# A change to a kernel

A Trainium2 kernel in raw Bass for eight cores. Each change is traced through the code before it is run; then its result is given, and at the end why.

## The inputs

From the reference program:

~~~python
kernel_name = 'mk_seq_postln_d2_jaxref_r8_3ec474'
~~~

The reference program's inputs, by name, type and shape, before any split over the cores:

~~~text
L0_attn_x: float32 [2, 1024, 128]
L0_attn_Wq: float32 [128, 128]
L0_attn_Wk: float32 [128, 128]
L0_attn_Wv: float32 [128, 128]
L0_attn_Wo: float32 [128, 128]
L0_attn_bo: float32 [128]
L0_ffn_q_w: float32 [128, 128]
L0_ffn_q_b: float32 [128]
L0_ffn_k_w: float32 [128, 64]
L0_ffn_k_b: float32 [64]
L0_ffn_v_w: float32 [128, 64]
L0_ffn_v_b: float32 [64]
L0_ffn_o_w: float32 [128, 128]
L0_ffn_o_b: float32 [128]
L0_ffn_router_w: float32 [128, 8]
L0_ffn_router_b: float32 [8]
L0_ffn_w1: float32 [8, 128, 256]
L0_ffn_b1: float32 [8, 256]
L0_ffn_w2: float32 [8, 256, 128]
L0_ffn_b2: float32 [8, 128]
L1_attn_Wq: float32 [16, 128, 64]
L1_attn_Wk: float32 [16, 128, 64]
L1_attn_Wv: float32 [16, 128, 64]
L1_attn_proj_w: float32 [128, 1024]
L1_attn_proj_b: float32 [128]
L1_ffn_gate_w: float32 [14, 128]
L1_ffn_w1: float32 [14, 128, 256]
L1_ffn_b1: float32 [14, 256]
L1_ffn_w2: float32 [14, 256, 128]
L1_ffn_b2: float32 [14, 128]
~~~

## The kernel

This version passes the check below. Parts that the changes do not touch are left out, as marked.

~~~python
from contextlib import ExitStack, contextmanager
import concourse.bass as bass
from concourse import mybir
F32 = mybir.dt.float32
F32R = mybir.dt.float32r
BF16 = mybir.dt.bfloat16
ALU = mybir.AluOpType
ACT = mybir.ActivationFunctionType
AX = mybir.AxisListType
P = 128
D = 128
B, S = 2, 1024
CORES = 8
SHARE = CORES // B
OWN = S // SHARE
OC = OWN // P
H = 16
BANK = 512
CB = BANK // P
CH = S // P
NB = S // BANK
G = 4
HG = H // G
HD = D // H
MROW = 0
ONE = HD
E0, E1 = 8, 14
F = 256
FC = F // P
HS = 64
XP = S // H
NP = OWN // XP
EPS = 1e-5
BIG = 1e30
class Phase:
    def __init__(self, nc, tag):
        self.nc, self.tag, self.buffers, self.semaphores = nc, tag, ExitStack(), []
    def sb(self, name, shape, dt=F32):
        return self.buffers.enter_context(self.nc.sbuf_tensor(f"{self.tag}_{name}", shape, dt))
    def sem(self, name):
        self.semaphores.append(self.nc.alloc_semaphore(name=f"{self.tag}_{name}"))
        return self.semaphores[-1]
    @contextmanager
    def block(self):
        with self.buffers:
            with self.nc.Block() as block:
                yield block
            self.nc.clear_and_free_semaphores(self.semaphores)
            self.nc.all_engine_barrier()
class Banks:
    def __init__(self, ph, tensors):
        self.full = [ph.sem(f"bank{i}_full") for i in range(len(tensors))]
        self.free = [ph.sem(f"bank{i}_free") for i in range(len(tensors))]
        self.tensors = tensors
    def place(self, n):
        return n % len(self.tensors), n // len(self.tensors)
    def claim(self, pe, place):
        b, i = place
        if i:
            pe.wait_ge(self.free[b], i)
        return self.tensors[b]
    def filled(self, eng, place):
        b, i = place
        eng.wait_ge(self.full[b], i + 1)
        return self.tensors[b]
    def read(self, eng, place):
        b, i = place
        eng.wait_ge(self.free[b], i + 1)
class Kept:
    def __init__(self, nc, stack):
        def sb(name, shape, dt=F32):
            return stack.enter_context(nc.sbuf_tensor(name, shape, dt))
# ... lines 73 to 84 left out
        self.s_out = nc.alloc_semaphore(name="output_stored")
        self.s_ex1 = nc.alloc_semaphore(name="second_experts_loaded")
        self.psum = stack.enter_context(nc.psum_tensor("psum", [P, 8, BANK], F32))
    def bank(self, i):
        return self.psum[:, i, :]
    def keep_warm(self, pe, times, cols=BANK, bank=7):
        for _ in range(times):
            pe.matmul(self.bank(bank)[:, 0:cols], self.maskq[:, 0:P], self.maskq[:, 0:cols], start=True, stop=True)
    def load_table(self, act, function, i=0):
        act.activation(self.table[:, i:i + 1], self.ident[:, 0:1], function)
class HeadBuffers:
    def __init__(self, nc, stack, later):
        def sb(name, shape, dt=F32):
            return stack.enter_context(nc.sbuf_tensor(name, shape, dt))
# ... lines 99 to 106 left out
        self.own = sb("own_sb", [P, SHARE])
        self.sums = sb("sums_sb", [P, HG])
        self.pack = sb("pack_sb", [P, 32])
        self.rows = sb("rows_sb", [P, 2])
        self.onerow = sb("onerow_sb", [P, 2])
# ... lines 112 to 120 left out
class Load:
    def __init__(self, K, hb, t):
        self.K, self.hb, self.t = K, hb, t
    def place(self, ph):
        self.mf = ph.sb("mask", [P, P])
        self.s_id, self.s_w, self.s_m, self.s_pick, self.s_zero, self.s_clear, self.s_small = (ph.sem(x) for x in (
            "identity", "weights", "masks", "rounded_constants", "zeros", "mask_cleared", "constants"))
        self.s_x = [ph.sem(f"x{n}") for n in range(NB)]
        self.s_t, self.s_xt = ph.sem("transposed"), ph.sem("transposes_out")
    def sync(self, sp):
        K, hb, t = self.K, self.hb, self.t
        xv = t["x"].rearrange("(c p) d -> p c d", p=P)
        sp.dma_start(hb.X[:, 0:CB, :], xv[:, 0:CB, :]).then_inc(self.s_x[0], 16)
        sp.dma_start(K.ident[:], t["ident"]).then_inc(self.s_id, 16)
        sp.dma_start(hb.X[:, CB:, :], xv[:, CB:, :]).then_inc(self.s_x[1], 16)
        for dst, src in [(hb.hw[0][:], t["hw0"]), (hb.hb[0][:], t["hb0"]), (hb.vb[0][:], t["vb0"].partition_broadcast(P))]:
            sp.dma_start(dst, src).then_inc(self.s_w, 16)
        sp.dma_start(self.mf[:], t["mask"]).then_inc(self.s_m, 16)
        small = [(hb.onerow[:], t["onerow"]), (hb.rows[:], t["rows"]), (hb.sums[:], t["sums"]), (hb.pack[:], t["pack"])]
        for dst, src in small:
            sp.dma_start(dst, src).then_inc(self.s_small, 16)
        sp.wait_ge(self.s_small, 16 * len(small))
    def gpsimd(self, pool):
        pool.memset(self.hb.v[:], 0.0).then_inc(self.s_zero, 1)
        pool.wait_ge(self.s_zero, 1)
        pool.memset(self.hb.v[:].rearrange("p c g (j r) -> p (c g j) r", r=32)[:, :, ONE:ONE + 1], 1.0)
        t, rounded = self.t, [(self.hb.pick, "pick"), (self.K.identr, "ident"), (self.hb.sel, "sel")]
        for dst, name in rounded:
            pool.dma_start(dst[:], t[name]).then_inc(self.s_pick, 16)
        K, hb = self.K, self.hb
        pool.wait_ge(self.s_id, 16)
        pool.tensor_copy(K.identb[:], K.ident[:])
        pool.wait_ge(self.s_m, 16)
        pool.wait_ge(self.s_clear, 1)
        pool.tensor_copy(K.maskq[:, BANK - P:], self.mf[:])
        pool.wait_ge(self.s_pick, 16 * len(rounded))
    def vector(self, dve):
        K, hb = self.K, self.hb
        dve.memset(K.maskq[:], 0.0).then_inc(self.s_clear, 1)
        dve.memset(hb.mz[:].bitcast(F32), 0.0)
        dve.memset(hb.rr[:].bitcast(F32), 0.0)
        for n in range(NB):
            dve.wait_ge(self.s_t, n + 1)
            dve.tensor_copy(hb.XT[:, BANK * n:BANK * n + BANK], K.bank(6 + n)).then_inc(self.s_xt, 1)
    def tensor(self, pe):
        K, hb = self.K, self.hb
        pe.wait_ge(self.s_clear, 1)
        K.keep_warm(pe, 7, BANK - P)
        pe.wait_ge(self.s_id, 16)
        for n in range(NB):
            pe.wait_ge(self.s_x[n], 16)
            for c in range(CB):
                last = pe.transpose(K.bank(6 + n)[:, P * c:P * c + P], hb.X[:, CB * n + c, :], K.ident[:])
            last.then_inc(self.s_t, 1)
        pe.wait_ge(self.s_w, 48)
def project_phase(nc, K, hb, tag, layer, queries, load=None):
    ph = Phase(nc, tag)
    banks = Banks(ph, [K.bank(i) for i in range(6)])
    s_hi = ph.sem("hi_made")
    nq = queries.shape[1]
    width = min(BANK, nq)
    units = [(0, BANK * n, BANK) for n in range(NB)] + [(1, a, width) for a in range(0, nq, width)] + \
            [(2, BANK * n, BANK) for n in range(NB)]
    if load:
        load.place(ph)
        units.sort(key=lambda u: u[1])
    weights, bias, vb = hb.hw[layer], hb.hb[layer], hb.vb[layer]
    rounded = [sum(kind < 2 for kind, _, _ in units[:n + 1]) for n in range(len(units))]
    with ph.block() as block:
        if load:
            block.sync(load.sync)
            block.gpsimd(load.gpsimd)
        @block.tensor
        def _(pe):
            if load:
                load.tensor(pe)
            for n, (kind, a, cols) in enumerate(units):
                w = banks.claim(pe, banks.place(n))
                if load:
                    pe.wait_ge(load.s_xt, a // BANK + 1)
                if kind < 2:
                    last = pe.matmul(w[:, 0:cols], weights[:, kind, :], (queries if kind else hb.XT)[:, a:a + cols],
                                     start=True, stop=True)
                else:
                    for c in range(CB):
                        last = pe.matmul(w[:, P * c:P * c + P], hb.XT[:, a + P * c:a + P * c + P],
                                         weights[:, kind, :], start=True, stop=True)
                last.then_inc(banks.full[n % 6], 1)
        @block.scalar
        def _(act):
            if load:
                act.wait_ge(load.s_clear, 1)
                act.activation(K.table[:, 0:1], K.maskq[:, 0:1], ACT.Identity)
                act.wait_ge(load.s_w, 48)
            for n, (kind, a, cols) in enumerate(units):
                if kind < 2:
                    w = banks.filled(act, banks.place(n))
                    act.activation(hb.hi[kind][:, a:a + cols], w[:, 0:cols], ACT.Identity,
                                   bias=bias[:, kind:kind + 1]).then_inc(s_hi, 1)
        @block.vector
        def _(dve):
            if load:
                load.vector(dve)
                dve.wait_ge(load.s_w, 48)
                dve.wait_ge(load.s_zero, 1)
            for n, (kind, a, cols) in enumerate(units):
                w = banks.filled(dve, banks.place(n))
                if kind < 2:
                    dve.wait_ge(s_hi, rounded[n])
                    last = dve.scalar_tensor_tensor(hb.lo[kind][:, a:a + cols], w[:, 0:cols], bias[:, kind:kind + 1],
                                                    hb.hi[kind][:, a:a + cols].bitcast(F32), ALU.add, ALU.subtract)
                else:
                    c = a // P
                    last = dve.tensor_tensor(
                        hb.v[:, c:c + CB].rearrange("p c g (j r) -> p c (g j) r", r=32)[:, :, :, 0:HD],
                        w.rearrange("p (c h r) -> p c h r", c=CB, r=HD),
                        vb[:].rearrange("p (h r) -> p h r", r=HD).unsqueeze(1).broadcast_to([P, CB, H, HD]), ALU.add)
                last.then_inc(banks.free[n % 6], 1)
class Job:
    def __init__(self, g, q0, qw, causal):
        self.g, self.q0, self.qw, self.causal = g, q0, qw, causal
        self.chunks = range((q0 + qw) // P if causal else CH)
        self.halves = range(2 if self.chunks[-1] >= CB else 1)
        self.each = 1 if causal else BANK // qw
        self.panels = [self.chunks[c:c + self.each] for c in range(0, len(self.chunks), self.each)]
        self.units = [(p, j, heads) for p in range(len(self.panels)) for j, heads in ((0, 2), (1, 1), (3, 1))]
        self.maxima = [(c, x, j) for x in self.halves for c in range(qw // P) for j in range(2)]
    def first(self, p):
        return max(0, P * self.panels[p][0] - self.q0) if self.causal else 0
    def width(self, p):
        return self.each * self.qw - self.first(p)
    def on_diagonal(self, p):
        return self.causal and P * self.panels[p][0] >= self.q0
    def keys(self, c, x):
        return min(BANK, self.q0 + P * c + P - BANK * x) if self.causal else BANK
    def diagonal(self, c, x):
        return self.causal and BANK * x + self.keys(c, x) == self.q0 + P * c + P
def attention_steps(jobs, late):
    timed, ready, made = [], [], {}
    vector, after = 0.0, {}
    for n, job in enumerate(jobs):
        if n >= 2:
            vector = max(vector, ready[n - 2])
        if job.g not in made:
            made[job.g] = True
            timed += [(vector - KEYS_AHEAD, ("keys", job.g, 0)), (vector - KEYS_AHEAD + 0.1, ("queries", job.g, 0))]
        before = vector - 1.0
        for i, (c, x, j) in enumerate(job.maxima):
            timed.append((before, ("max", n, i)))
            before, vector = vector, vector + 2 * job.keys(c, x) * VECTOR_NS + VECTOR_FIXED
        timed.append((vector + 0.4, ("top", n, 0)))
        ready.append(vector + 2.0)
    scalar = 0.0
    for n, job in enumerate(jobs):
        scalar = max(scalar, ready[n])
        before = scalar - 0.5
        for i, (p, j, heads) in enumerate(job.units):
            timed.append((before, ("score", n, i)))
            before, scalar = scalar, scalar + heads * job.width(p) * SCALAR_NS + SCALAR_FIXED
            if j + heads == HG:
                timed.append((scalar + (1.6 if job.on_diagonal(p) else 0.7), ("weigh", n, p)))
        timed.append((scalar + 2.6, ("out", n, 0)))
        if n < len(jobs) - late:
            timed += [(scalar + 8.0, ("reciprocal", n, 0)), (scalar + 14.0, ("inverse", n, 0))]
        else:
            timed += [(scalar + at, (kind, n, 0)) for kind, at in (("sums", 3.4), ("spread", 4.2), ("pack", 5.4))]
    return [s for _, s in sorted(timed, key=lambda x: x[0])]
VECTOR_NS, VECTOR_FIXED, SCALAR_NS, SCALAR_FIXED, KEYS_AHEAD = 1.04e-3, 0.15, 0.83e-3, 0.17, 4.0
WORK_STEPS = ("max", "top", "keys", "queries", "inverse", "sums", "spread", "pack")
WORK = 2
TURNS = (0, 1), (2,), (0,), (1, 2), (0,), (2,)
RING, OUTPUTS = 4, 4
def attention_phase(nc, K, hb, tag, jobs, scale, late, ahead=()):
    ph = Phase(nc, tag)
    kp, qp, v, rr = hb.kp, hb.qp, hb.v, hb.rr
    widest = max(job.qw for job in jobs)
    pr = [ph.sb(f"pr{i}", [P, HG, BANK]) for i in range(RING)]
    mx = ph.sb("mx", [P, 2, CB, 2, HG])
    oe = [ph.sb(f"oe{i}", [P, widest]) for i in range(OUTPUTS)]
    inv = [ph.sb(f"inv{i}", [P, widest]) for i in range(2)]
    ct = [ph.sb(f"ct{i}", [P, widest]) for i in range(2)]
    dn = ph.sb("dn", [P, 2, 16])
    rd = ph.sb("rd", [P, 16])
    inverses = [ph.sb(f"inverses{i}", [P, CB * HG]) for i in range(2)]
    rh = ph.sb("rh", [P, 2, 16], F32R)
    banks = Banks(ph, [K.psum[:, 2 * i:2 * i + 2, :] for i in range(WORK)])
    o_ps = K.bank(7)
    s_step = ph.sem("vector_step")
    s_mx = ph.sem("half_maxima")
    s_st, s_p, s_pv, s_oe = (ph.sem(x) for x in ("scores", "exp_done", "weighed", "outputs_read"))
    s_dn, s_rd, s_rr, s_ct = (ph.sem(x) for x in (
        "denominators_spread", "reciprocals", "reciprocals_back", "context"))
    s_ctc = [ph.sem(f"context_packed{i}") for i in range(2)]
    s_ahead, s_sel, s_k = ph.sem("ahead"), ph.sem("masked"), ph.sem("even_keys")
    steps, last = attention_steps(jobs, late), len(jobs) - 1
    work = {s: banks.place(n) for n, s in enumerate(s for s in steps if s[0] in WORK_STEPS)}
    unit_no = {s[1:]: n for n, s in enumerate(s for s in steps if s[0] == "score")}
    keys_no = {s[1]: n for n, s in enumerate(s for s in steps if s[0] == "keys")}
    panel_no = {s[1:]: n for n, s in enumerate(s for s in steps if s[0] == "weigh")}
    unit_banks, user = [], {}
    for at in range(len(unit_no)):
        taken = TURNS[at % len(TURNS)]
        unit_banks.append((taken, max(user.get(b, -1) for b in taken)))
        user.update(dict.fromkeys(taken, at))
    panel_units = {(n, jobs[n].units[i][0]): at + 1 for (n, i), at in unit_no.items()}
    selected = {(n, p): at for at, (n, p) in enumerate(k for k in panel_no if jobs[k[0]].on_diagonal(k[1]))}
    def tile(at, w):
        taken = unit_banks[at][0]
        return K.psum[:, WORK * 2 + taken[0]:WORK * 2 + taken[-1] + 1, 0:w]
    with ph.block() as block:
        @block.sync
        def _(sp):
            for kind, n, i in steps:
                if kind == "out" and n <= last - late:
                    qw = jobs[n].qw
                    sp.wait_ge(s_oe, n + 1)
                    sp.dma_start(dn[:, n % 2, 0:qw // 32],
                                 oe[n % OUTPUTS][ONE::32, 0:qw].rearrange("j (a f) -> j a f", a=32)).then_inc(s_dn, 16)
                if kind == "reciprocal":
                    qw = jobs[n].qw
                    sp.wait_ge(s_rd, n + 1)
                    if n:
                        banks.read(sp, work["inverse", n - 1, 0])
                    for part in range(2):
                        sp.dma_start(rr[ONE + part::32, 0:qw].bitcast(F32).rearrange("j (a f) -> j a f", a=32),
                                     rh[:, part, 0:qw // 32].bitcast(F32)).then_inc(s_rr, 16)
                if kind == "out" and n == 0:
                    for dst, src in ahead:
                        sp.dma_start(dst, src).then_inc(s_ahead, 16)
                if kind == "inverse":
                    job = jobs[n]
                    sp.wait_ge(s_ct, n + 1)
                    for j in range(HG):
                        sp.dma_start(hb.ctc[HD * (HG * job.g + j):HD * (HG * job.g + j + 1), job.q0:job.q0 + job.qw],
                                     ct[n % 2][32 * j:32 * j + HD, 0:job.qw]).then_inc(s_ctc[n % 2], 16)
            for i in range(2):
                sp.wait_ge(s_ctc[i], 16 * HG * len(jobs[i:last - late + 1:2]))
            if ahead:
                sp.wait_ge(s_ahead, 16 * len(ahead))
        @block.gpsimd
        def _(pool):
            zero = pool.to_reg(0.0)
            for s in steps:
                kind, n, i = s
                if kind == "weigh" and jobs[n].on_diagonal(i):
                    a = jobs[n].first(i)
                    x = pr[panel_no[n, i] % RING][:, :, a:a + P]
                    pool.wait_ge(s_p, panel_units[n, i])
                    pool.affine_select(x, x, [[0, HG], [1, P]], ALU.is_ge, zero, base=0,
                                       channel_multiplier=-1).then_inc(s_sel, 1)
                if kind == "inverse":
                    job = jobs[n]
                    banks.read(pool, work[s])
                    if n >= 2:
                        pool.wait_ge(s_ctc[n % 2], 16 * HG * (n // 2))
                    pool.tensor_tensor(ct[n % 2][:, 0:job.qw], oe[n % OUTPUTS][:, 0:job.qw], inv[n % 2][:, 0:job.qw],
                                       ALU.mult).then_inc(s_ct, 1)
        @block.scalar
        def _(act):
            K.load_table(act, ACT.Exp)
            for s in steps:
                kind, n, i = s
                if kind == "keys":
                    w = banks.filled(act, work[s])
                    act.activation(kp[:, 0, n, :].rearrange("p (x k) -> p x k", x=NB), w, ACT.Identity,
                                   bias=hb.onerow[:, 0:1], scale=hb.rows[:, 0:1]).then_inc(s_k, 1)
                if kind == "top":
                    job, w = jobs[n], banks.filled(act, work[s])
                    act.activation(qp[:, job.g, job.q0:job.q0 + job.qw], w[:, 0, 0:job.qw], ACT.Copy)\
                       .then_inc(banks.free[work[s][0]], 1)
                if kind == "score":
                    job = jobs[n]
                    p, j, heads = job.units[i]
                    at, a, w = unit_no[n, i], job.first(p), job.width(p)
                    act.wait_ge(s_st, at + 1)
                    if panel_no[n, p] >= RING:
                        act.wait_ge(s_pv, panel_no[n, p] - RING + 1)
                    act.activation(pr[panel_no[n, p] % RING][:, j:j + 2 * heads - 1:2, a:a + w], tile(at, w), ACT.Exp,
                                   scale=scale).then_inc(s_p, 1)
                if kind == "out":
                    act.wait_ge(s_pv, panel_no[n, len(jobs[n].panels) - 1] + 1)
                    if n >= OUTPUTS:
                        act.wait_ge(s_ct, n - OUTPUTS + 1)
                    act.activation(oe[n % OUTPUTS][:, 0:jobs[n].qw], o_ps[:, 0:jobs[n].qw], ACT.Copy).then_inc(s_oe, 1)
                if kind == "pack":
                    job, w = jobs[n], banks.filled(act, work[s])
                    r = slice(32 * job.g, 32 * job.g + 32)
                    act.activation(hb.ctc[r, job.q0:job.q0 + job.qw], w[r, 0, 0:job.qw], ACT.Copy)\
                       .then_inc(banks.free[work[s][0]], 1)
                if kind == "inverse":
                    w = banks.filled(act, work[s])
                    if n >= 2:
                        act.wait_ge(s_ct, n - 1)
                    act.activation(inv[n % 2][:, 0:jobs[n].qw], w[:, 0, 0:jobs[n].qw], ACT.Copy)\
                       .then_inc(banks.free[work[s][0]], 1)
        @block.vector
        def _(dve):
            for s in steps:
                kind, n, i = s
                if kind == "keys":
                    w = banks.filled(dve, work[s])
                    dve.wait_ge(s_k, keys_no[n] + 1)
                    dve.tensor_scalar(kp[:, 1, n, :].rearrange("p (x k) -> p x k", x=NB), w, hb.rows[:, 1:2],
                                      hb.onerow[:, 1:2], ALU.mult, ALU.add).then_inc(banks.free[work[s][0]], 1)
                if kind == "queries":
                    w = banks.filled(dve, work[s])
                    nq = max(job.q0 + job.qw for job in jobs)
                    if nq > BANK:
                        src, dst = w, qp[:, n, :].rearrange("p (x k) -> p x k", x=NB)
                    else:
                        src, dst = w[:, 0, 0:nq], qp[:, n, 0:nq]
                    dve.tensor_copy(dst, src).then_inc(banks.free[work[s][0]], 1)
                if kind == "sums":
                    w, cols = banks.filled(dve, work[s]), HG * (jobs[n].qw // P)
                    dve.reciprocal(inverses[n % 2][:, 0:cols], w[:, 0, 0:cols]).then_inc(banks.free[work[s][0]], 1)
                if kind == "spread":
                    w, qw = banks.filled(dve, work[s]), jobs[n].qw
                    if n - 2 > last - late:
                        banks.filled(dve, work["pack", n - 2, 0])
                    elif n >= 2:
                        dve.wait_ge(s_ctc[n % 2], 16 * HG * (n // 2))
                    dve.tensor_tensor(ct[n % 2][:, 0:qw], oe[n % OUTPUTS][:, 0:qw], w[:, 0, 0:qw], ALU.mult)\
                       .then_inc(banks.free[work[s][0]], 1)
                if kind == "max":
# ... lines 445 to 448 left out
                    if n >= 2 and i == 0:
                        banks.filled(dve, work["top", n - 2, 0])
                    dst = mx[:, n % 2, c, x, j::2] if len(job.halves) == 2 else \
                        mz[:, c, 32 * j + MROW::64]
                    dve.reduce_max(dst, w[:, :, 0:keys], AX.X, negate=True).then_inc(banks.free[work[s][0]], 1)
                    if len(job.halves) == 2 and i == len(job.maxima) - 1:
                        for unit in range(i - WORK + 1, i + 1):
                            banks.read(dve, work["max", n, unit])
                        dve.tensor_tensor(mz[:, 0:job.qw // P, MROW::32], mx[:, n % 2, 0:job.qw // P, 0, :],
                                          mx[:, n % 2, 0:job.qw // P, 1, :], ALU.min).then_inc(s_mx, 1)
                if kind == "reciprocal":
                    f = jobs[n].qw // 32
                    dve.wait_ge(s_dn, 16 * (n + 1))
                    dve.reciprocal(rd[:, 0:f], dn[:, n % 2, 0:f]).then_inc(s_step, 1)
                    if n:
                        dve.wait_ge(s_rr, 32 * n)
# ... lines 465 to 470 left out
        def _(pe):
            pairs = 0
            for s in steps:
# ... lines 474 to 489 left out
                if kind == "top":
                    job, w = jobs[n], banks.claim(pe, work[s])[:, 0, :]
                    a = slice(job.q0, job.q0 + job.qw)
                    if len(job.halves) == 2:
                        pairs += 1
                        pe.wait_ge(s_mx, pairs)
                    else:
                        for unit in range(len(job.maxima) - WORK, len(job.maxima)):
                            banks.read(pe, work["max", n, unit])
                    pe.matmul(w[:, 0:job.qw], hb.pick[:, 2, job.g], hb.hi[1][:, a], start=True, stop=False)
# ... lines 500 to 504 left out
                if kind == "max":
# ... lines 506 to 514 left out
                    for h in range(2):
                        r = slice(64 * h, 64 * h + 64)
                        last_pass = pe.matmul(w[:, h, 0:keys], qp[r, job.g, q:q + P],
                                              kp[r, j, job.g, BANK * x:BANK * x + keys], start=True, stop=not diagonal)
                    if not n:
                        K.keep_warm(pe, 2)
                    if diagonal:
# ... lines 522 to 525 left out
                if kind == "score":
                    job = jobs[n]
                    p, j, heads = job.units[i]
                    at, a, w = unit_no[n, i], job.first(p), job.width(p)
                    if i == 0:
                        banks.read(pe, work["top", n, 0])
                    if unit_banks[at][1] >= 0:
                        pe.wait_ge(s_p, unit_banks[at][1] + 1)
                    span = w // job.each
                    for h in range(heads):
                        r = slice(64 * (j // 2 + h), 64 * (j // 2 + h) + 64)
                        for k, c in enumerate(job.panels[p]):
                            last_pass = pe.matmul(tile(at, w)[:, h, span * k:span * k + span],
                                                  kp[r, j % 2, job.g, P * c:P * c + P],
                                                  qp[r, job.g, job.q0 + a:job.q0 + job.qw], start=True, stop=True)
                    last_pass.then_inc(s_st, 1)
                if kind == "weigh":
                    job, a = jobs[n], jobs[n].first(i)
                    if (n, i) in selected:
# ... lines 545 to 547 left out
                    if n and i == 0:
                        pe.wait_ge(s_oe, n)
                    for k, c in enumerate(job.panels[i]):
                        for j in range(HG):
                            last_pass = pe.matmul(o_ps[32 * j:32 * j + 32, a:job.qw], v[:, c, job.g, 32 * j:32 * j + 32],
                                                  pr[panel_no[n, i] % RING][:, j, job.qw * k + a:job.qw * k + job.qw],
                                                  start=(c == 0), stop=(c == job.chunks[-1]))
                    last_pass.then_inc(s_pv, 1)
                if kind == "sums":
                    w = banks.claim(pe, work[s])[:, 0, :]
                    pe.wait_ge(s_oe, n + 1)
                    for c in range(jobs[n].qw // P):
                        last_pass = pe.matmul(w[:, HG * c:HG * c + HG], oe[n % OUTPUTS][:, P * c:P * c + P], hb.sums[:],
                                              start=True, stop=True)
                    last_pass.then_inc(banks.full[work[s][0]], 1)
                if kind == "spread":
                    w = banks.claim(pe, work[s])[:, 0, :]
                    banks.read(pe, work["sums", n, 0])
                    for c in range(jobs[n].qw // P):
                        for j in range(HG):
                            each = inverses[n % 2][:, HG * c + j:HG * c + j + 1].broadcast_to([P, 32])
                            last_pass = pe.matmul(w[32 * j:32 * j + 32, P * c:P * c + P], each, K.ident[:],
                                                  start=True, stop=True)
                    last_pass.then_inc(banks.full[work[s][0]], 1)
                if kind == "pack":
                    w, g, qw = banks.claim(pe, work[s])[:, 0, :], jobs[n].g, jobs[n].qw
                    banks.read(pe, work["spread", n, 0])
                    pe.matmul(w[32 * g:32 * g + 32, 0:qw], hb.pack[:], ct[n % 2][:, 0:qw], start=True,
                              stop=True).then_inc(banks.full[work[s][0]], 1)
                if kind == "inverse":
                    w = banks.claim(pe, work[s])[:, 0, :]
                    pe.wait_ge(s_rr, 32 * (n + 1))
                    pe.matmul(w[:, 0:jobs[n].qw], hb.sel[:], rr[:, 0:jobs[n].qw], start=True,
                              stop=True).then_inc(banks.full[work[s][0]], 1)
WARM = 14
def norm_phase(nc, K, tag, X, XT, add, hb=None, out=None, split=False, router=None):
# ... lines 584 to 602 left out
    with ph.block() as block:
        @block.sync
        def _(sp):
            if out is not None:
                ov = out.rearrange("(c p) d -> p c d", p=P)
                for n in range(nb):
                    sp.wait_ge(s_x, n + 1)
                    sp.dma_start(ov[:, cb * n:cb * n + cb, :], X[:, cb * n:cb * n + cb, :]).then_inc(K.s_out, 16)
                sp.wait_ge(K.s_out, 16 * nb)
        @block.gpsimd
        def _(pool):
            for n in range(nb):
                xs = X[:, cb * n:cb * n + cb, :]
                other = xs if add == "moe" else K.acc[:] if add == "clip" else bias.unsqueeze(1).broadcast_to([P, cb, D])
                pool.tensor_tensor(z[:, n], xs, other, ALU.add).then_inc(s_z, 1)
        @block.scalar
        def _(act):
            def evacuate(n):
                w = banks.filled(act, banks.place(n))
                a = slice(cols * n, cols * n + cols)
                last = act.activation(XT[:, a], w[:, 0:cols], ACT.Copy)
                if split:
                    last.then_inc(s_xt, 1)
                    last = act.activation(K.xh[:, a], w[:, 0:cols], ACT.Copy)
                    last.then_inc(s_xh, 1)
                    act.wait_ge(s_xh, n + 1)
                    act.sem_inc(banks.free[n % 2], 1)
                else:
                    last.then_inc(banks.free[n % 2], 1)
# ... lines 632 to 647 left out
        def _(dve):
            steps = [0]
            def then(ins):
                steps[0] += 1
                ins.then_inc(s_v, 1)
                dve.wait_ge(s_v, steps[0])
            for n in range(nb):
# ... lines 655 to 676 left out
                dve.wait_ge(s_std, n + 1)
                then(dve.reciprocal(rs[:, n % 2, :], std[:, n % 2, :]))
                dve.scalar_tensor_tensor(shift[:, n % 2, :], mv[:, n % 2, :, 0], -1.0, rs[:, n % 2, :],
                                         ALU.mult, ALU.mult).then_inc(s_rs, 1)
# ... lines 681 to 696 left out
        def _(pe):
# ... lines 698 to 713 left out
            if add == "context":
# ... lines 715 to 719 left out
                last.then_inc(banks.full[nb % 2], 1)
            if router is not None:
                pe.wait_ge(s_xt, nb)
                for c in range(OC):
# ... lines 724 to 733 left out
        def _(pe):
            pe.matmul(w, hb.hw[1][:, 3, :], hb.ctc[:, 0:OWN], start=True, stop=True).then_inc(s_y, 1)
            pe.wait_ge(s_mt, 1)
            for c in range(OC):
                pe.matmul(K.bank(6)[:, P * c:P * c + rw.shape[1]], mt[:, P * c:P * c + P], rw[:], start=True, stop=True)
        @block.scalar
        def _(act):
            act.wait_ge(s_y, 1)
            act.activation(mt[:], w, ACT.Identity, bias=hb.ob[:]).then_inc(s_mt, 1)
            act.activation(K.xh[:], w, ACT.Identity, bias=hb.ob[:]).then_inc(s_xh, 1)
        @block.vector
        def _(dve):
            dve.wait_ge(s_mt, 1)
            dve.wait_ge(s_xh, 1)
            dve.tensor_tensor(K.xl[:], mt[:], K.xh[:].bitcast(F32), ALU.subtract)
class Experts:
    def __init__(self, nc, stack, tag, experts):
        def sb(name, shape, dt=F32):
            return stack.enter_context(nc.sbuf_tensor(f"{tag}_{name}", shape, dt))
        self.n = experts
        self.w1 = sb("w1", [D, experts, F])
        self.w2 = sb("w2", [P, experts, FC, D])
        self.b1 = sb("b1", [P, experts, FC])
        self.b2 = sb("b2", [P, D])
    def split_buffers(self, nc, stack):
        self.w1h, self.w1l = (stack.enter_context(nc.sbuf_tensor(f"w1{x}_{self.n}", [D, self.n, F], F32R)) for x in "hl")
    def loads(self, t, n):
        loads = [(self.b1[:], t[f"b1_{n}"]), (self.b2[:], t[f"b2_{n}"])]
        for e in range(self.n):
            loads += [(self.w1[:, e, :], t[f"w1_{n}"][e]),
                      (self.w2[:, e], t[f"w2_{n}"][e].rearrange("(c p) d -> p c d", p=P))]
        return loads
def experts_phase(nc, K, ex, tag, weights, floor, plus, ahead=(), later=(), split=False):
    ph = Phase(nc, tag)
    E = ex.n
# ... lines 769 to 784 left out
    DOWN = len(down_ps)
    def over(x):
        return x.unsqueeze(2).broadcast_to([P, OC, E])
    with ph.block() as block:
        @block.sync
        def _(sp):
            for dst, src in ahead:
                sp.dma_start(dst, src).then_inc(s_ahead, 16)
            for dst, src in later:
                sp.dma_start(dst, src).then_inc(K.s_ex1, 16)
            if ahead:
                sp.wait_ge(s_ahead, 16 * len(ahead))
        @block.gpsimd
        def _(pool):
            pool.memset(comb[:], 0.0).then_inc(s_comb, 1)
            for e in range(0 if split else E):
                pool.wait_ge(s_wh, e + 1)
                pool.tensor_tensor(ex.w1l[:, e, :], ex.w1[:, e, :], ex.w1h[:, e, :].bitcast(F32),
                                   ALU.subtract).then_inc(s_ws, 1)
# ... lines 804 to 826 left out
        def _(dve):
            steps = [0]
            def then(ins):
                steps[0] += 1
                ins.then_inc(s_v, 1)
                dve.wait_ge(s_v, steps[0])
# ... lines 833 to 837 left out
            then(dve.reduce_sum(m[:, 1, :], pb[:], AX.X))
            then(dve.reciprocal(m[:, 2, :], m[:, 1, :]))
            then(dve.tensor_tensor(pb[:], pb[:], over(m[:, 2, :]), ALU.mult))
            for i in range(2):
# ... lines 842 to 849 left out
            then(dve.tensor_scalar(m[:, 6, :], m[:, 6, :], plus, floor, ALU.add, ALU.max))
            then(dve.reciprocal(m[:, 7, :], m[:, 6, :]))
            for i in range(2):
                then(dve.tensor_tensor(m[:, 3 + i, :], m[:, 3 + i, :], m[:, 7, :], ALU.mult))
# ... lines 854 to 866 left out
        def _(pe):
            def up(e):
                if not split:
                    pe.wait_ge(s_ws, e + 1)
                w = up_banks.claim(pe, up_banks.place(e))
                for f in range(FC):
                    a, r = slice(P * f, P * f + P), slice(OWN * f, OWN * f + OWN)
                    pe.matmul(w[:, r], ex.w1h[:, e, a], K.xh[:], start=True, stop=False)
                    pe.matmul(w[:, r], ex.w1h[:, e, a], K.xl[:], start=False, stop=False)
                    last = pe.matmul(w[:, r], ex.w1l[:, e, a], K.xh[:], start=False, stop=True)
                last.then_inc(up_banks.full[e % 3], 1)
            def down(e):
                up_banks.read(pe, up_banks.place(e))
                pe.wait_ge(s_g, (FC - 1) * (e + 1))
                if e >= DOWN:
                    pe.wait_ge(s_acc, OC * (e - DOWN + 2))
                for c in range(OC):
                    for f in range(FC):
                        last = pe.matmul(down_ps[e % DOWN][:, P * c:P * c + P], hid[e % 2][:, f, P * c:P * c + P],
                                         ex.w2[:, e, f, :], start=(f == 0), stop=(f == FC - 1))
                last.then_inc(s_dn, 1)
# ... lines 888 to 902 left out
class RowWeights:
    def __init__(self, nc, stack):
        def sb(name, shape):
            return stack.enter_context(nc.sbuf_tensor(name, shape, F32))
        self.wq = sb("wq", [D, H * HS])
        self.wk = sb("wk", [D, H * HS])
        self.wv = sb("wv", [D, H * HS])
        self.pw = sb("pw", [P, H // 2, D])
ROW_TILES = [(c, x) for c in range(CH) for x in (1, 0) if x or c < CB]
ROW_MAXIMA = [(c, x) for c in range(CH - 1, -1, -1) for x in (0, 1) if c >= CB or not x]
ROW_PROJECTIONS = [(kind, h) for kind in "qkv" for h in range(2)]
ROW_WORK, ROW_SCORES = 4, 2
ROW_WORK_STEPS = ("project", "max", "top", "denominators", "out")
def row_tile(c, x):
    return max(BANK * x, P * c), BANK * x + BANK
def row_steps():
    timed, lagging = [], []
    for n in range(NP):
        done, total = 0, sum(4 * (S - P * c) for c in range(CH))
        for c in range(CH):
            for i, (chunk, x) in enumerate(ROW_TILES):
                if chunk == c:
                    a, b = row_tile(c, x)
                    timed.append((n + done / total, ("score", n, i)))
                    done += 2 * (b - a)
            lagging.append(("weigh", n, c))
            if len(lagging) > ROW_LAG:
                timed.append((n + done / total, lagging.pop(0)))
                done += 2 * (S - P * c)
        timed += [(n - 1 + ROW_MAX_FROM + (ROW_MAX_TO - ROW_MAX_FROM) * (i + 0.5) / len(ROW_MAXIMA), ("max", n, i))
                  for i in range(len(ROW_MAXIMA))]
        timed += [(n - 1 + ROW_TOP_AT[x], ("top", n, x)) for x in range(2)]
        timed += [(n + ROW_DENOMINATORS_AT[n == NP - 1][x], ("denominators", n, x)) for x in range(2)]
    timed += [(NP + 0.1, weigh) for weigh in lagging]
    for pair in range(OC):
        timed += [(2 * pair - 2 + 0.1 + 0.1 * i, ("project", pair, i)) for i in range(len(ROW_PROJECTIONS))]
        timed.append((2 * pair + 2.9, ("out", pair, 0)))
    return [s for _, s in sorted(timed, key=lambda x: x[0])]
ROW_LAG = 2
ROW_MAX_FROM, ROW_MAX_TO, ROW_TOP_AT = 0.05, 0.95, (0.99, 0.85)
ROW_DENOMINATORS_AT = (1.05, 1.4), (0.93, 1.4)
def rows_phase(nc, K, rw, tag, scale, spare, ex, loaded):
# ... lines 945 to 956 left out
    vd = [nc.dram_tensor(f"{tag}_values{i}", [P * H, HS], F32).ap() for i in range(OC)]
# ... lines 958 to 967 left out
    TILES, UNITS = len(ROW_TILES), len(ROW_MAXIMA)
    chunk_tiles = {c: i + 1 for i, (c, _) in enumerate(ROW_TILES)}
    def heads(x, rows, h, odd):
        return x[rows, :].rearrange("p (t i) -> p i t", i=H)[:, 8 * h + odd:8 * h + 8:2, :]
    with ph.block() as block:
        @block.sync
# ... lines 974 to 1009 left out
        def _(act):
            K.load_table(act, ACT.Exp)
            for s in steps:
                kind, n, i = s
                if kind == "project":
# ... lines 1015 to 1021 left out
                    else:
                        for odd in range(2):
                            act.activation(heads((ka if what == "k" else qa)[n], slice(0, HS), h, odd),
                                           w[HS * odd:HS * odd + HS, :].rearrange("p (i t) -> p i t", i=4),
                                           ACT.Copy).then_inc(s_rnd, 1)
# ... lines 1027 to 1030 left out
                if kind == "score":
                    c, x = ROW_TILES[i]
                    a, b = row_tile(c, x)
                    at = TILES * n + i
                    act.wait_ge(s_st, at + 1)
                    if c and n:
                        act.wait_ge(s_pv, CH * (n - 1) + c + 1)
                        act.wait_ge(s_add, (CH - 1) * (n - 1) + c)
                    if not c and n >= 2:
                        banks.filled(act, work["denominators", n - 2, 1])
                    dst = pr[c][:, a - P * c:b - P * c] if c else ps[n % 2][:, a:b]
                    act.activation(dst, tiles[at % ROW_SCORES][:, 0:b - a], ACT.Exp, scale=scale).then_inc(s_p, 1)
        @block.vector
        def _(dve):
            dve.wait_ge(s_const, 2)
            for s in steps:
                kind, n, i = s
                if kind == "project" and ROW_PROJECTIONS[i][0] != "v":
# ... lines 1049 to 1051 left out
                    for odd in range(2):
                        dve.wait_ge(s_rnd, 8 * n + 2 * i + odd + 1)
                        last = dve.tensor_tensor(heads(lo[n], rows, h, odd),
                                                 w[HS * odd:HS * odd + HS, :].rearrange("p (i t) -> p i t", i=4),
                                                 heads(hi[n], slice(0, HS), h, odd).bitcast(F32), ALU.subtract)
                    last.then_inc(banks.free[work[s][0]], 1)
                if kind == "max":
# ... lines 1059 to 1070 left out
                    if (c, x) == (CB, 1):
                        banks.read(dve, work[s])
                        dve.tensor_tensor(mz[:, n % 2, CB:, HS], mx[:, n % 2, :, 0], mx[:, n % 2, :, 1],
                                          ALU.min).then_inc(s_mx, 1)
                if kind == "weigh" and i:
                    if i == 1:
                        dve.wait_ge(s_pv, CH * n + 1)
# ... lines 1078 to 1081 left out
                if kind == "denominators":
# ... lines 1083 to 1085 left out
                    a = slice(BANK // 2 * i, BANK // 2 * i + BANK // 2)
                    dve.reciprocal(ri[:, a], w[:, 0:BANK // 2]).then_inc(banks.free[work[s][0]], 1)
                    if i:
                        for x in range(2):
# ... lines 1090 to 1096 left out
        def _(pe):
            for s in steps:
# ... lines 1099 to 1132 left out
                if kind == "score":
                    c, x = ROW_TILES[i]
                    a, b = row_tile(c, x)
                    at, pair, s0 = TILES * n + i, n // 2, S * (n % 2)
                    if i < 2:
                        pe.wait_ge(s_kb, 16 * (pair + 1))
                        pe.wait_ge(s_one, pair + 1)
                        banks.read(pe, work["top", n, x])
                    if at >= ROW_SCORES:
                        pe.wait_ge(s_p, at - ROW_SCORES + 1)
                    w = tiles[at % ROW_SCORES]
                    pe.matmul(w[:, 0:b - a], ka[pair][:, s0 + P * c:s0 + P * c + P], qa[pair][:, s0 + a:s0 + b],
                              start=True, stop=False)
                    pe.matmul(w[:, 0:b - a], kb[pair][0:HS + 1, s0 + P * c:s0 + P * c + P],
                              qb[pair][0:HS + 1, s0 + a:s0 + b], start=False, stop=True).then_inc(s_st, 1)
                if kind == "weigh":
                    pe.wait_ge(s_sel, CH * n + i + 1)
                    if i == 0:
# ... lines 1151 to 1179 left out
def build(nc, t):
    with ExitStack() as stack:
        K = Kept(nc, stack)
# ... lines 1183 to 1198 left out
        with ExitStack() as layer1:
# ... lines 1200 to 1208 left out
            norm_phase(nc, K, "norm1", K.xo, K.xto, "moe")
            rows_phase(nc, K, rw, "attn2", HS ** -0.5, ex0.w1, ex1, 16 * len(second))
            norm_phase(nc, K, "norm2", K.xo, K.xto, "rows", split=True, router=K.router[1][0])
            experts_phase(nc, K, ex1, "moe1", K.router[1], 1e-10, 0.0, split=True)
        norm_phase(nc, K, "norm3", K.xo, K.xto, "clip", out=t["out"])
CAUSAL_ORDER = [(0, BANK, 0)] + [(BANK, BANK, g) for g in range(G)] + [(0, BANK, g) for g in range(1, G)]
def kernel(**inputs):
# ... lines 1216 to 1220 left out
    def head_columns(w, stride, hd):
        out = np.zeros(w.shape[:-1] + (H, HD), f32)
        out[..., :hd] = w.reshape(w.shape[:-1] + (H, stride))[..., :hd]
        return out.reshape(w.shape[:-1] + (H * HD,))
    def head_weights(wk, bk, wq, bq, wv, bv, wo, hd):
        return (np.stack([head_columns(wk, hd, hd), head_columns(wq, HD, hd), head_columns(wv, hd, hd),
                          head_columns(wo.T, hd, hd).T], axis=1),
                np.stack([head_columns(bk, hd, hd), head_columns(bq, HD, hd)], axis=1), head_columns(bv, hd, hd))
# ... lines 1229 to 1232 left out
    for g in range(G):
        for j in range(HG):
            for r in range(HD):
                src, dst = HD * (HG * g + j) + r, 32 * j + r
                pick[src, 0, g, [dst + HD, dst + 3 * HD]] = 1.0
                pick[src, 1, g, dst + 2 * HD] = 1.0
# ... lines 1239 to 1245 left out
    arrays = {
# ... lines 1247 to 1251 left out
        "sel": ((rows[:, None] // 32 == rows[None, :] // 32) & (rows[:, None] % 32 // 2 == ONE // 2)).astype(f32),
        "sums": ((rows[:, None] // 32 == np.arange(HG)) & (rows[:, None] % 32 == ONE)).astype(f32),
        "pack": ((rows[:, None] // 32 == np.arange(32) // HD) & (rows[:, None] % 32 == np.arange(32) % HD)).astype(f32),
        "hw0": hw0, "hb0": hb0, "vb0": vb0, "bo0": a["L0_attn_bo"],
        "hw1": hw1, "hb1": hb1, "vb1": vb1, "ob1": a["L0_ffn_o_b"].reshape(D, 1),
        "rw0": a["L0_ffn_router_w"],
        "rb0": a["L0_ffn_router_b"],
        "rank0": np.tile(np.arange(E0, 0, -1, dtype=f32), (P, 1)),
# ... lines 1260 to 1266 left out
        "rank1": np.tile(np.arange(E1, 0, -1, dtype=f32), (P, 1)),
# ... lines 1268 to 1274 left out
    each = [{"x": a["L0_attn_x"][i // SHARE], "own": np.tile(np.eye(SHARE, dtype=f32)[i % SHARE], (P, 1))}
# ... lines 1276 to 1278 left out
    for name in list(arrays) + ["x", "own"]:
# ... lines 1280 to 1282 left out
        tensors[name] = nc.dram_tensor(f"in_{name}", per_core[0].shape, mybir.dt.from_np(per_core[0].dtype),
                                       kind="ExternalInput").ap()
    tensors["out"] = nc.dram_tensor("out", (OWN, D), F32, kind="ExternalOutput").ap()
    build(nc, tensors)
    result = run_bass_kernel_spmd(nc, feeds, core_ids=list(range(CORES)))
    return np.concatenate([result.results[i]["out"] for i in range(CORES)]).reshape(B, S, D)
~~~

## The check

Each version is built for the chip and then run in the instruction-level simulator with its race detector on. The run must end, and the outputs must be finite and agree with the reference within bounds. A version can fail by a data race, a semaphore race, a deadlock, NaN or inf, wrong values, a read of memory that it has not written, or a refusal by the build. The simulator fills memory that was never written with NaN and refuses most reads of bytes that still belong to an earlier tile. The race detector takes semaphore waits and drains, with what follows from them, as order. Queue order serves between TensorE's matmuls and transposes, except in the row-tile case below; on another engine it does not order a compute instruction's write after an earlier compute instruction's read, whatever the distance. It also counts as data races, when nothing orders them, two engines on one PSUM bank and 32-partition quadrant, reads included; two matmuls from different row tiles of one tiling mode into one bank and quadrant; and two Pool instructions in which different Q7 cores both read or both write the same 16 partitions, the cores being counted from each operand's start partition. A wait on an engine's compute instruction covers its earlier compute instructions. Most reads of SBUF or PSUM bytes last written under another tensor's name are refused, padding included.

## Change 1, to the kernel above

~~~diff
--- before.py
+++ after.py
@@ -270,21 +270,25 @@
             before, vector = vector, vector + 2 * job.keys(c, x) * VECTOR_NS + VECTOR_FIXED
         timed.append((vector + 0.4, ("top", n, 0)))
         ready.append(vector + 2.0)
-    scalar = 0.0
+    scalar, lagging = 0.0, []
     for n, job in enumerate(jobs):
         scalar = max(scalar, ready[n])
         before = scalar - 0.5
         for i, (p, j, heads) in enumerate(job.units):
             timed.append((before, ("score", n, i)))
+            if not j:
+                lagging.append((n, p))
+                if len(lagging) > LAG:
+                    timed.append((before, ("weigh", *lagging.pop(0))))
             before, scalar = scalar, scalar + heads * job.width(p) * SCALAR_NS + SCALAR_FIXED
-            if j + heads == HG:
-                timed.append((scalar + (1.6 if job.on_diagonal(p) else 0.7), ("weigh", n, p)))
-        timed.append((scalar + 2.6, ("out", n, 0)))
+        timed.append((scalar + 6.0, ("out", n, 0)))
         if n < len(jobs) - late:
-            timed += [(scalar + 8.0, ("reciprocal", n, 0)), (scalar + 14.0, ("inverse", n, 0))]
+            timed += [(scalar + 12.0, ("reciprocal", n, 0)), (scalar + 18.0, ("inverse", n, 0))]
         else:
-            timed += [(scalar + at, (kind, n, 0)) for kind, at in (("sums", 3.4), ("spread", 4.2), ("pack", 5.4))]
+            timed += [(scalar + at, (kind, n, 0)) for kind, at in (("sums", 7.0), ("spread", 8.0), ("pack", 9.0))]
+    timed += [(scalar + 2.0, ("weigh", *panel)) for panel in lagging]
     return [s for _, s in sorted(timed, key=lambda x: x[0])]
+LAG = 2
 VECTOR_NS, VECTOR_FIXED, SCALAR_NS, SCALAR_FIXED, KEYS_AHEAD = 1.04e-3, 0.15, 0.83e-3, 0.17, 4.0
 WORK_STEPS = ("max", "top", "keys", "queries", "inverse", "sums", "spread", "pack")
 WORK = 2
~~~

### Trace

**Step 1. The hunks in order.** There is one hunk, all of it inside `attention_steps`, plus one constant.
- `scalar, lagging = 0.0, []`: adds a list that persists across jobs.
- In the unit loop: at each unit with `j == 0`, `(n, p)` is queued. If more than `LAG` are queued, the oldest is issued as a `weigh` at `before`, appended after the `score` of the same time.
- The old `weigh` append (0.7 or 1.6 after the panel's exp) is removed.
- `out` moves from `scalar + 2.6` to `scalar + 6.0`, `reciprocal`/`inverse` move to 12.0/18.0, and `sums`/`spread`/`pack` to 7.0/8.0/9.0.
- After all jobs, the remaining panels are issued at `scalar + 2.0`.
- `LAG = 2` is new at module level.

No buffer, shape or semaphore is created. The order of steps on TensorE, Scalar, Vector and Pool changes, and `work`, `unit_no` and `panel_no` follow from that order.

**Step 2. Names and the list.** `LAG` is read only when the function is called, after the module has loaded, so its place below the function is harmless. `("weigh", *lagging.pop(0))` is a triple such as `("weigh", 0, 2)`, the form the consumers unpack. Every panel is queued once and issued once. With two left at the end, `scalar + 2.0` comes before the last job's `out` at `scalar + 6.0`. The stable sort keeps their order.

**Step 3. Where a lagged weigh lands.** For a four-panel job 0, the queue receives (0,0), (0,1), (0,2), and at panel 2 issues (0,0). At panel 3 it issues (0,1). Panels (0,2) and (0,3) stay queued. They are issued when job 1's panels 0 and 1 start, so `weigh(0,3)` follows four score units of job 1 in the step list. `out(0)`, however, is still placed relative to job 0's own end. Question: can `out(0)` come in the list before `weigh(0,3)`, and does anything the weigh needs then sit behind `out(0)` on the Scalar queue?

**Step 4. Real times for the causal jobs.** `CAUSAL_ORDER` gives (0,512,0) first, then (512,512,g). The line in `build` that consumes it is left out; the numbers below take its tuples as q0, qw, g.
- Job 0 vector: `chunks` 0..3, so one half and 8 maxima, with keys 128, 256, 384, 512, each twice. The sum of `2*keys*1.04e-3 + 0.15` is 5.32 + 1.20 = 6.52. `ready[0]` = 8.52.
- Job 1 vector: two halves. The first has 8 maxima at 512 keys, 8 × 1.215 = 9.72; the second takes 6.52. `vector` = 6.52 + 16.24 = 22.76. `top(1)` is at 23.16, and `ready[1]` = 24.76.
- Job 0 scalar: starts at 8.52. Panel widths are 512, 384, 256, 128, costing 2.21, 1.785, 1.36, 0.935, together 6.29. It ends at 14.81. `out(0)` is now at 20.81.
- Job 1 scalar: `max(14.81, 24.76)` = 24.76, so `before` = 24.26. `score(1,0)` is at 24.26 and `weigh(0,2)` is at 24.26 just after it; `weigh(0,3)` comes with panel 1's first unit, later still.

The list order is therefore `out(0)` 20.81, `top(1)` 23.16, `score(1,0)` 24.26, `weigh(0,2)`, ..., `weigh(0,3)`.

**Step 5. Scalar engine at `out(0)`.** It executes `act.wait_ge(s_pv, panel_no[n, len(jobs[n].panels) - 1] + 1)`. `panel_no[0,3]` is 3, so the wait is `s_pv >= 4`. Each `weigh` increments `s_pv` once on TensorE. Only `weigh(0,0)` and `weigh(0,1)` precede this point, so `s_pv` stands at 2. Scalar goes no further until both `weigh(0,2)` and `weigh(0,3)` have run.

**Step 6. TensorE on the way to `weigh(0,2)`.** It reaches `score(1,0)` first, with `i == 0`: `banks.read(pe, work["top", n, 0])`. That waits on `free` of the work slot of `top(1)`. The increment comes from Scalar's `top` branch: `act.activation(qp[...], w[:, 0, 0:job.qw], ACT.Copy).then_inc(banks.free[work[s][0]], 1)`. This copy is at 23.16 in the list, behind `out(0)` at 20.81 on the same instruction stream.

Could another instruction raise that `free` count in its place? `banks.read` waits for use number `i + 1` of the slot. Each use is released once by its reader, and `claim` lets the next use of that slot begin only after the earlier release. So the count cannot be reached without this copy.

The cycle is: Scalar waits for `weigh(0,2)` and `weigh(0,3)`; those sit behind `score(1,0)` on TensorE; `score(1,0)` waits for Scalar's `top(1)` copy, which sits behind `out(0)`. The waits execute in each engine's own stream, so no timing on the chip can break it.

**Step 7. Comparison with the order before.** Previously `weigh(0,3)` was at 14.81 + 1.6 = 16.41 and `out(0)` at 17.41, both ahead of `top(1)` at 23.16. The added 3.4 on `out` is smaller than the idle time until job 1 starts, which is why the lag across jobs is not covered.

**Step 8. Does the failure depend on the hidden job list?** Taking a non-causal phase of four jobs with `qw` 256: 8 maxima cost 9.72 per job, and four panels of width 512 cost 2.21 each. `ready[0]` = 11.72, so job 0 ends at 20.56 and `out(0)` is at 26.56. Job 1 starts at 21.44, and `weigh(0,3)` is near 23.06, before `out(0)`, so the first cycle is absent.

But `weigh(1,0)` is issued at job 1's panel 2, near 25.27. There TensorE executes `if n and i == 0: pe.wait_ge(s_oe, n)`, requiring `out(0)`. Scalar's list has `score(1,7)` at about 25.86, before `out(0)`; its `act.wait_ge(s_st, at + 1)` needs a matmul that TensorE issues only after `weigh(1,0)`. That is a second cycle, of the opposite sign. How `build` lists these jobs is not shown, but the same step builder is exposed on both sides.

**Step 9. Remaining places.** `pr` has `RING = 4` panels and the guard `panel_no - RING + 1`, indexed by weigh order, which stays the panel order. With two panels lagging, the fourth following exp still waits on a weigh listed earlier, so the ring adds no cycle. The `o_ps` bank keeps its guards `s_pv` and `s_oe`; nothing there becomes unordered. The diagonal selection on Pool follows the same weigh order and waits on `s_p`, which is raised by exps listed earlier. No operand, shape or space changes.

**Step 10. Weighing.** The fault met first is the circular wait between `out(0)` on Scalar and `score(1,0)`/`weigh(0,2)` on TensorE in the causal attention, certain for that job order. No race, value or space fault comes ahead of it. The forecast is that the kernel stops in its first causal attention phase, with Scalar at `s_pv >= 4` and TensorE at the release of `top(1)`.

Verdict before the run: it deadlocks (chance of passing: 3 in 100).

### Result

The version deadlocked.

~~~text
DeadlockException: Deadlock detected!
simulate(): machine quiescent with 31 timeline(s) still parked — deadlock:
  core 0 I-1330: parked on SemWait { wait: SyncWait { sync_type: semaphore, id: 105, ant_name: Some("attn0_bank1_free"), wait_mode: sem_ge_imm, wait_value: Some(16), wait_reg: None }, receive_overhead_ns: 12 }
  core 0 I-191: parked on SemWait { wait: SyncWait { sync_type: semaphore, id: 111, ant_name: Some("attn0_outputs_read"), wait_mode: sem_ge_imm, wait_value: Some(1), wait_reg: None }, receive_overhead_ns: 0 }
  core 0 I-271: parked on SemWait { wait: SyncWait { sync_type: semaphore, id: 104, ant_name: Some("attn0_bank0_free"), wait_mode: sem_ge_imm, wait_value: Some(21), wait_reg: None }, receive_overhead_ns: 35 }
[cut]
~~~

## Trying a fix

Steps 4 to 6 found it: `attn0_bank1_free` at 16 is `top(1)`, work use 31; `attn0_outputs_read` at 1 is `out(0)`; `attn0_bank0_free` at 21 fits `inverse(0)`, use 40. The printed message is cut. Each job must drain its panels before `out`, and `out` must precede step 8's `weigh(1,0)`.

~~~diff
--- before.py
+++ after.py
@@ -282,10 +282,11 @@
                     timed.append((before, ("weigh", *lagging.pop(0))))
             before, scalar = scalar, scalar + heads * job.width(p) * SCALAR_NS + SCALAR_FIXED
-        timed.append((scalar + 6.0, ("out", n, 0)))
+        timed += [(scalar + 2.0, ("weigh", *panel)) for panel in lagging]
+        lagging.clear()
+        timed.append((scalar + 2.6, ("out", n, 0)))
         if n < len(jobs) - late:
             timed += [(scalar + 12.0, ("reciprocal", n, 0)), (scalar + 18.0, ("inverse", n, 0))]
         else:
             timed += [(scalar + at, (kind, n, 0)) for kind, at in (("sums", 7.0), ("spread", 8.0), ("pack", 9.0))]
-    timed += [(scalar + 2.0, ("weigh", *panel)) for panel in lagging]
     return [s for _, s in sorted(timed, key=lambda x: x[0])]
 LAG = 2
~~~

The last two weighs of a job now stand at 2.0 after its end, `out` at 2.6, and the next job's first weigh at 3.5 or later, so both cycles of the trace are gone. The unchanged 12.0 and 18.0 leave `inverse(n-1)` only 0.29 ahead of `reciprocal(n)` between short causal jobs, which holds. `spread(n)` still follows `inverse(n-2)`, and the ring waits look backwards. The hidden job lists are the remaining risk. Chance of passing: 88 in 100.

The patched version passed the check.

The pass confirms that draining each job's panels at 2.0 and placing `out` at 2.6 removes the deadlock in the simulator; the patched version was not run on a chip. The patch cures the fault but gives up the `lagging` list that persists across jobs and the later `out`. No run tested either move alone. The first try's "is `top(1)`" rests on an assumed job list, since the line that consumes `CAUSAL_ORDER` is left out; with that list the printed formulas do give `top(1)` use 31 and `inverse(0)` use 40. The 0.29 also rests on that list, and on a value of `late`, not printed, that leaves two adjacent short jobs a `reciprocal`.

## Why change 1 failed

The deciding rule, from the code, is that each engine runs its steps in list order, so a wait for a step listed later never ends when that step's engine must first wait for something queued behind the waiting step. Before the change, a job's last `weigh` came 0.7 or 1.6 after its last exp and `out` at 2.6, before the next job's first `weigh`. A chip would hang too: the Trainium skill's page "Debugging Trainium Hangs" names unsatisfiable semaphore waits.

The trace in hindsight. The forecast was right. Steps 4 to 6 decided it, and their times recount from the printed formulas. They rest on the causal job list that step 4 assumes.

Step 8 rests on a guessed non-causal list and was not run as such in the failing version. Its arithmetic recounts. With that list the patched version lacks this cycle too: the flush comes at 22.56 and `out(0)` at 23.16, before `weigh(1,0)` at about 25.27.

To carry over. When a change lets steps lag across a job boundary in a shared step list, place each consumer after the lagged producers it waits for, then follow every engine's in-order queue for a loop through the next job's steps, including where the engine idles between jobs.
